# A change to a kernel

A Trainium2 kernel in raw Bass for eight cores. Each change is traced through the code before it is run; then its result is given, and at the end why.

## The inputs

From the reference program:

~~~python
kernel_name = 'mk_seq_postln_d1_jaxref_1024_683f3a'
def setup_inputs(seed: int = 0):
    np.random.seed(seed)
    _w = jnp.asarray
    def _L0_attn_setup():
        import jax, jax.numpy as jnp
        import numpy as np
        DIM = 1024
        NUM_HEADS = 16
        NUM_KV_HEADS = 2
        HEAD_DIM = DIM // NUM_HEADS
        REPEATS = NUM_HEADS // NUM_KV_HEADS
        WINDOW = 256
        HALF = WINDOW // 2
        BATCH, SEQ = (2, 2048)
        key = jax.random.key(seed)
        ks = jax.random.split(key, 9)
        sc = 1.0 / np.sqrt(DIM)
        return {'x': jax.random.normal(ks[0], (BATCH, SEQ, DIM), jnp.float32), 'Wq': jax.random.normal(ks[1], (DIM, NUM_HEADS * HEAD_DIM), jnp.float32) * sc, 'bq': jax.random.normal(ks[2], (NUM_HEADS * HEAD_DIM,), jnp.float32) * 0.01, 'Wk': jax.random.normal(ks[3], (DIM, NUM_KV_HEADS * HEAD_DIM), jnp.float32) * sc, 'bk': jax.random.normal(ks[4], (NUM_KV_HEADS * HEAD_DIM,), jnp.float32) * 0.01, 'Wv': jax.random.normal(ks[5], (DIM, NUM_KV_HEADS * HEAD_DIM), jnp.float32) * sc, 'bv': jax.random.normal(ks[6], (NUM_KV_HEADS * HEAD_DIM,), jnp.float32) * 0.01, 'Wo': jax.random.normal(ks[7], (DIM, DIM), jnp.float32) * sc, 'bo': jax.random.normal(ks[8], (DIM,), jnp.float32) * 0.01}
    _L0_attn_in = _L0_attn_setup()
    def _L0_ffn_setup():
        import jax, jax.numpy as jnp
        import numpy as np
        DIM = 1024
        def _reference_tuple_inner(x, W_r, W_k, W_v, mu_r, mu_k):
            B, T, C = x.shape
            x_prev = jnp.concatenate([jnp.zeros((B, 1, C), x.dtype), x[:, :-1, :]], axis=1)
            xr = mu_r * x + (1.0 - mu_r) * x_prev
            xk = mu_k * x + (1.0 - mu_k) * x_prev
            r = jax.nn.sigmoid(jnp.einsum('btc,dc->btd', xr, W_r))
            k = jnp.einsum('btc,dc->btd', xk, W_k)
            k_act = jnp.square(jax.nn.relu(k))
            out = r * jnp.einsum('btc,dc->btd', k_act, W_v)
            new_state = x[:, -1, :]
            return (out, new_state)
        key = jax.random.key(seed)
        ks = jax.random.split(key, 6)
        B, T, C = (8, 2048, DIM)
        x = jax.random.normal(ks[0], (B, T, C), dtype=jnp.float32)
        s = 1.0 / np.sqrt(C)
        W_r = jax.random.uniform(ks[1], (C, C), jnp.float32, -s, s)
        W_k = jax.random.uniform(ks[2], (C, C), jnp.float32, -s, s)
        W_v = jax.random.uniform(ks[3], (C, C), jnp.float32, -s, s)
        mu_r = jax.random.uniform(ks[4], (C,), jnp.float32)
        mu_k = jax.random.uniform(ks[5], (C,), jnp.float32)
        return {'x': x, 'W_r': W_r, 'W_k': W_k, 'W_v': W_v, 'mu_r': mu_r, 'mu_k': mu_k}
    _L0_ffn_in = _L0_ffn_setup()
    _d = {
        "L0_attn_x": _L0_attn_in["x"],
        "L0_attn_Wq": _L0_attn_in["Wq"],
        "L0_attn_bq": _L0_attn_in["bq"],
        "L0_attn_Wk": _L0_attn_in["Wk"],
        "L0_attn_bk": _L0_attn_in["bk"],
        "L0_attn_Wv": _L0_attn_in["Wv"],
        "L0_attn_bv": _L0_attn_in["bv"],
        "L0_attn_Wo": _L0_attn_in["Wo"],
        "L0_attn_bo": _L0_attn_in["bo"],
        "L0_ffn_W_r": _L0_ffn_in["W_r"],
        "L0_ffn_W_k": _L0_ffn_in["W_k"],
        "L0_ffn_W_v": _L0_ffn_in["W_v"],
        "L0_ffn_mu_r": _L0_ffn_in["mu_r"],
        "L0_ffn_mu_k": _L0_ffn_in["mu_k"],
    }
    _x0 = _d["L0_attn_x"]
    _d["L0_attn_x"] = jax.random.normal(jax.random.fold_in(jax.random.key(seed), 1), (4, 4096, 1024), dtype=_x0.dtype)
    del _x0
    return _d
~~~

## The kernel

This version passes the check below. Parts that the changes do not touch are left out, as marked.

~~~python
import numpy as np
import concourse.bass as bass
import concourse.mybir as mybir
from concourse.bass_utils import run_bass_kernel_spmd
from contextlib import ExitStack
F32 = mybir.dt.float32
BF16 = mybir.dt.bfloat16
AF = mybir.ActivationFunctionType
ALU = mybir.AluOpType
D = 1024
KC = 8
B_ = 4
S = 4096
T = 2048
NT = 16
NR = NT + 1
XC = 2368
XO = (0, 448, 960, 1472, 1984)
XW = (448, 512, 512, 512, 384)
VT = (4, 4, 4, 4, 3)
TP = 6
QLO = (191, 0, 0, 0, 0)
QHI = (448, 512, 512, 512, 256)
KB = 320
HSTEP = 16
NSTEP = 8 * NT + 1
HROW = 2
NH = 4
F0 = 59
MIX_SLOTS = ((49, 51, 59, 1), (81, 83, 91, 1), (113, 115, 123, 1), (144, 145, 149, 2))
BIG = 1.0e30
def pos(t, i):
    n = 8 * t + i
    return n + (n >= HSTEP)
def step(n):
    if n == HSTEP:
        return None
    return divmod(n - (n > HSTEP), 8)
def row_tile(a):
    return a if a < HROW else a - 1
def q_group(t):
    return 0 if t < 2 else 1 + (t - 2) // 4
def key_group(t):
    return (t + 3) // 4
def o_slot(a):
    if a <= HROW:
        return (20, 23, 28)[a]
    return pos(row_tile(a), 7) + 8
def zx_slot(a):
    return 13 + 2 * a if a < 2 else o_slot(a - 2) + 5
def av_slot(t, half):
    return pos(t, 4 * half + 3) + 5
TPS = sorted([(pos(t, i) + 3, t, i) for t in range(TP) for i in range(8)]
             + [(HSTEP + 3, None, 0)], key=lambda x: x[0])
TP_INDEX = {(t, i): k for k, (_, t, i) in enumerate(TPS)}
TP_AT = {}
for _n, _t, _i in TPS:
    TP_AT.setdefault(_n, []).append((_t, _i))
AV = sorted([(av_slot(t, h), t, h) for t in range(NT) for h in range(2)] + [(HSTEP + 6, None, 0)],
            key=lambda x: x[0])
AV_INDEX = {(t, h): k for k, (_, t, h) in enumerate(AV)}
AV_AT = {}
for _n, _t, _h in AV:
    AV_AT.setdefault(_n, []).append((_t, _h))
def row_last_av(a):
    return AV_INDEX[(None, 0)] if a == HROW else AV_INDEX[(row_tile(a), 1)]
def row_first_av(a):
    return AV_INDEX[(None, 0)] if a == HROW else AV_INDEX[(row_tile(a), 0)]
def plan_units():
    units, slots = [], {}
    def put(n, u):
        slots.setdefault(n, []).append(len(units))
        units.append(u)
# ... lines 74 to 103 left out
    assert not early
    return units, slots, n
UNITS, SLOT, NUNIT = plan_units()
INDEX = {u: k for k, u in enumerate(UNITS)}
UNIT_SLOT = {k: n for n, us in SLOT.items() for k in us}
NSLOT = NUNIT + 8
BY_ACT = "Kqkr"
ACT_COUNT, DVE_COUNT = [], []
for _u in UNITS:
    ACT_COUNT.append((ACT_COUNT[-1] if ACT_COUNT else 0) + (_u[0] in BY_ACT))
    DVE_COUNT.append((DVE_COUNT[-1] if DVE_COUNT else 0) + (_u[0] not in BY_ACT))
def slot_of(u):
    return UNIT_SLOT[INDEX[u]]
def mix_plan():
    at = {}
    for h, (d, xk, xr, rate) in enumerate(MIX_SLOTS):
        for c in range(2):
            at.setdefault(d + c // rate, []).append(("d", h, c))
        for c in range(8):
            at.setdefault(xk + c // rate, []).append(("xk", h, c))
            at.setdefault(xr + c // rate, []).append(("xr", h, c))
        at.setdefault(prev_slot(h), []).append(("prev", h, 0))
    return at
def prev_slot(h):
    _, _, xr, rate = MIX_SLOTS[h]
    return xr + 8 // rate
MIX = mix_plan()
def y_slot(a):
    n = o_slot(a) + 5
    t = row_tile(a)
    if a > HROW and t >= 4:
        n = max(n, prev_slot(t // 4 - 1) + 1 + t % 4)
    return n
def build_nc():
    nc = bass.Bass("TRN2", target_bir_lowering=False)
    st = ExitStack()
    def dram(name, shape, kind="ExternalInput"):
        return nc.dram_tensor(name, shape, F32, kind=kind)
    def sb(name, shape, dt=BF16):
        return st.enter_context(nc.sbuf_tensor(name, shape, dt))
    def sem(name):
        return st.enter_context(nc.semaphore(name))
# ... lines 146 to 163 left out
    w16o = sb("w16o", [128, KC, D])
    w16r = sb("w16r", [128, KC, D])
    w16kf = sb("w16kf", [128, KC, D])
    w16vf = sb("w16vf", [128, KC, D])
    qy = sb("qy", [128, NT, 8, 128])
# ... lines 169 to 175 left out
    ao = sb("ao", [128, 2, 8, 128])
# ... lines 177 to 179 left out
    zb = sb("zb", [128, 2, D], F32)
    junk = sb("junk", [128, D])
    bo16 = sb("bo16", [1, D])
    ones1 = sb("ones1", [1, 128])
# ... lines 184 to 190 left out
    rall = sb("rall", [128, 2, 16], F32)
    shal = sb("shal", [128, 2], F32)
    st1 = sb("st1", [128, 2, 12], F32)
    st2 = sb("st2", [128, 2, 12], F32)
    mhalf = sb("mhalf", [128, 1], F32)
    psc = st.enter_context(nc.psum_tensor("psc", [128, 4, 512], F32))
    po = st.enter_context(nc.psum_tensor("po", [128, 2, 256], F32))
    ptp = st.enter_context(nc.psum_tensor("ptp", [128, 1024], BF16))
    pm = st.enter_context(nc.psum_tensor("pm", [128, 2, 512], F32))
    def xt(g, kc, lo, hi):
        return bufx[:, g % 2, kc * XW[g] + lo:kc * XW[g] + hi]
    w16k = early[:, 0:1024].rearrange("p (a b) -> p a b", b=128)
    w16v = early[:, 1024:2048].rearrange("p (a b) -> p a b", b=128)
    q0 = early[:, 2048:2048 + 8 * 257].rearrange("p (a b) -> p a b", b=257)
    dif = early[:, 0:4096].rearrange("p (a b) -> p a b", b=512)
    xk = bufx[:, 1, :].rearrange("p (a b) -> p a b", b=512)
    xr = bufx[:, 0, :].rearrange("p (a b) -> p a b", b=512)
    kact = bufq[:, 0:4, :].rearrange("p a (b c) -> p (a b) c", c=512)
    th = [bufq[:, 4 + 2 * h:6 + 2 * h, :].bitcast(F32).rearrange("p a b -> p (a b)") for h in range(2)]
    bq_s, bk_s = cols[:, 0:8], cols[:, 8:9]
    m_lo, m_hi = cols[:, 10:11], cols[:, 11:12]
    mur_s, muk_s = cols[:, 12:20], cols[:, 20:28]
    d_cols, d_mask, d_ident, d_bo = sem("d_cols"), sem("d_mask"), sem("d_ident"), sem("d_bo")
    d_wk, d_wv, d_wo = sem("d_wk"), sem("d_wv"), sem("d_wo")
    d_wr, d_wkf, d_wvf = sem("d_wr"), sem("d_wkf"), sem("d_wvf")
    d_wq = [sem("d_wq%d" % j) for j in range(8)]
# ... lines 217 to 219 left out
    d_out = [sem("d_out%d" % j) for j in range(2)]
    d_pt = [sem("d_pt%d" % j) for j in range(4)]
    d_bv = sem("d_bv")
    d_yT = [sem("d_yT%d" % j) for j in range(4)]
    d_yh = sem("d_yh")
    s_qk, s_mm, s_av, s_tp, s_c = sem("s_qk"), sem("s_mm"), sem("s_av"), sem("s_tp"), sem("s_c")
    s_cst, s_mx, s_rc, s_nm = sem("s_cst"), sem("s_mx"), sem("s_rc"), sem("s_nm")
    s_rch, s_nmh, s_qh = sem("s_rch"), sem("s_nmh"), sem("s_qh")
    s_te = sem("s_te")
    s_ed, s_z2, s_pc, s_d, s_mix = sem("s_ed"), sem("s_z2"), sem("s_pc"), sem("s_d"), sem("s_mix")
    s_ex, s_ea, s_ao, s_sq1 = sem("s_ex"), sem("s_ea"), sem("s_ao"), sem("s_sq1")
    s_y, s_ka, s_sq2, s_o = sem("s_y"), sem("s_ka"), sem("s_sq2"), sem("s_o")
    s_p, s_ln1, s_ln2 = sem("s_p"), sem("s_ln1"), sem("s_ln2")
    def tensor(e):
        def masked(n, x, g, s, kind):
            edges = psc[64 * s:64 * s + 64, 2 * (n % 2) + x, 0:KB] \
                .rearrange("p (c w) -> p c w", w=64)[:, 0:5:4, :]
            return e.matmul(edges, ident[64 * g:64 * g + 64, 64 * g:64 * g + 64], mask[64 * g:64 * g + 64, kind, :, :],
                            start=False, stop=True, tile_position=(64 * g, 64 * s), skip_group_check=True)
        def scores(n):
            if n >= 2:
                e.wait_ge(s_ex, n - 1)
            if n == HSTEP:
                e.wait_ge(s_qh, 1)
# ... lines 244 to 247 left out
                for g in range(2):
                    mm = masked(n, 0, g, g, 1)
                mm.then_inc(s_qk, 1)
                return
            t, i = step(n)
            if i == 0:
                e.wait_ge(s_ea, ACT_COUNT[INDEX[("K", key_group(t), 0)]])
            if t in (0, 2, 6, 10, 14):
                e.wait_ge(s_ea, ACT_COUNT[INDEX[("q", q_group(t), i)]])
            for x in range(2):
                for g in range(2):
# ... lines 259 to 266 left out
                                  start=True, stop=False, tile_position=(64 * g, 64 * s),
                                  skip_group_check=True)
            for x in range(2):
                for g in range(2):
                    mm = masked(n, x, g, g ^ x, 0)
            mm.then_inc(s_qk, 1)
        def unit(u):
            kind, a, b = UNITS[u]
            bank = u % 2
            if u >= 2:
                if UNITS[u - 2][0] in BY_ACT:
                    e.wait_ge(s_ea, ACT_COUNT[u - 2])
                else:
                    e.wait_ge(s_ed, DVE_COUNT[u - 2])
            if kind == "K":
                if a >= 1:
                    e.wait_ge(d_xt[a], 64)
                else:
                    e.wait_ge(d_wk, 16)
                for kc in range(KC):
                    if a == 0 and kc % 2 == 0:
                        e.wait_ge(d_x0[kc // 2], 16)
                    mm = e.matmul(pm[:, bank, 0:XW[a]], w16k[:, kc, :], xt(a, kc, 0, XW[a]),
                                  start=(kc == 0), stop=(kc == KC - 1))
            elif kind == "V":
                if a == 0:
                    e.wait_ge(d_wv, 16)
                    for kc in range(KC):
                        e.matmul(pm[64:128, bank, 0:128], xt(0, kc, 0, 64), w16v[:, kc, :],
                                 start=(kc == 0), stop=(kc == KC - 1), tile_position=(0, 64))
                for j in range(a == 0, VT[a]):
                    lo = 128 * j - 64 * (a == 0)
                    for kc in range(KC):
                        mm = e.matmul(pm[:, bank, 128 * j:128 * j + 128], xt(a, kc, lo, lo + 128),
                                      w16v[:, kc, :], start=(kc == 0), stop=(kc == KC - 1))
            elif kind == "q":
                if a == 0:
                    e.wait_ge(d_wq[b], 16)
                for kc in range(KC):
                    mm = e.matmul(pm[:, bank, 0:QHI[a] - QLO[a]],
                                  bufq[:, b, 128 * kc:128 * kc + 128],
                                  xt(a, kc, QLO[a], QHI[a]),
                                  start=(kc == 0), stop=(kc == KC - 1))
            elif kind == "o":
                if b == 0:
                    e.wait_ge(s_ao, row_last_av(a) + 1)
                if a == 0 and b == 0:
                    e.wait_ge(d_wo, 128)
                    e.wait_ge(d_bo, 16)
                    e.wait_ge(s_cst, 1)
                for kc in range(KC):
                    e.matmul(pm[:, bank, :], ao[:, a % 2, kc, :], w16o[:, kc, 512 * b:512 * b + 512],
                             start=(kc == 0), stop=False)
                mm = e.matmul(pm[:, bank, :], ones1[:, :], bo16[:, 512 * b:512 * b + 512],
                              start=False, stop=True)
            elif kind == "k":
                if a == 0 and b == 0:
                    e.wait_ge(d_wkf, 128)
                for kc in range(KC):
                    if b == 0:
                        e.wait_ge(s_mix, 16 * a + kc + 1)
                    mm = e.matmul(pm[:, bank, :], w16kf[:, kc, 128 * b:128 * b + 128], xk[:, kc, :],
                                  start=(kc == 0), stop=(kc == KC - 1))
            elif kind == "r":
                h, t = divmod(a, 4)
                if a == 0 and b == 0:
                    e.wait_ge(d_wr, 128)
                if t == 0 and b == 0:
                    e.wait_ge(s_mix, 16 * h + 16)
                for kc in range(KC):
                    mm = e.matmul(pm[:, bank, :], xr[:, kc, 128 * t:128 * t + 128],
                                  w16r[:, kc, 512 * b:512 * b + 512],
                                  start=(kc == 0), stop=(kc == KC - 1))
            else:
                h, t = divmod(a, 4)
                if t == 0 and b == 0:
                    e.wait_ge(s_ka, 8 * h + 8)
                if a == 0 and b == 0:
                    e.wait_ge(d_wvf, 128)
                for kc in range(KC):
                    mm = e.matmul(pm[:, bank, :], kact[:, kc, 128 * t:128 * t + 128],
                                  w16vf[:, kc, 512 * b:512 * b + 512],
                                  start=(kc == 0), stop=(kc == KC - 1))
            mm.then_inc(s_mm, 1)
        def p_chunks(t, i):
            k = TP_INDEX[(t, i)]
            if k >= 1:
                e.wait_ge(s_te, k)
            if t is None:
                e.wait_ge(s_nmh, 1)
            else:
                e.wait_ge(s_nm, 4 * t + i // 2 + 1)
            p = ph if t is None else p16[:, i, :]
            for c in range(3 if t is None else 5):
                mm = e.transpose(ptp[:, 128 * c:128 * c + 128], p[:, 128 * c:128 * c + 128], ident[:, :])
            mm.then_inc(s_tp, 1)
        def values(t, half):
            if AV_INDEX[(t, half)] >= 1:
                e.wait_ge(s_ao, AV_INDEX[(t, half)])
            if t < TP:
                e.wait_ge(s_te, TP_INDEX[(t, 4 * half + 3)] + 1)
            else:
                e.wait_ge(d_pt[2 * half], 16 * (t - TP + 1))
                e.wait_ge(d_pt[2 * half + 1], 16 * (t - TP + 1))
            if half == 0:
                e.wait_ge(s_ed, DVE_COUNT[INDEX[("V", min((t + 3) // 4, 4), 0)]])
            pairs = slice(4 * half, 4 * half + 4)
            for x in range(2):
                for k in range(2):
                    for g in range(2):
                        s = g ^ x
                        e.matmul(po[64 * g:64 * g + 64, x, :],
                                 v16[:, t + 1 + x + k, 64 * g:64 * g + 64],
                                 pt[:, pairs, 3 * x + k, 64 * s:64 * s + 64],
                                 start=(k == 0), stop=False,
                                 tile_position=(0, 64 * g), skip_group_check=True)
                if x == 1:
                    e.wait_ge(s_c, AV_INDEX[(t, half)] + (AV_INDEX[(t, half)] < AV_INDEX[(None, 0)]))
                for g in range(2):
                    s = g ^ x
                    mm = e.matmul(po[64 * g:64 * g + 64, x, :],
                                  v16[64 * x:64 * x + 64, t + 3 - 2 * x, 64 * g:64 * g + 64],
                                  pt[64 * x:64 * x + 64, pairs, 2, 64 * s:64 * s + 64],
                                  start=False, stop=True,
                                  tile_position=(64 * x, 64 * g), skip_group_check=True)
                if x == 0:
                    mm.then_inc(s_c, 1)
            mm.then_inc(s_av, 1)
        def values_halo():
            e.wait_ge(s_ao, AV_INDEX[(None, 0)])
            e.wait_ge(s_te, TP_INDEX[(None, 0)] + 1)
            for k in range(2):
                for g in range(2):
                    e.matmul(po[64 * g:64 * g + 64, 0, 0:8], v16[:, 1 + k, 64 * g:64 * g + 64],
                             pth[:, 1 + k, 64 * g:64 * g + 64:8],
                             start=(k == 0), stop=False,
                             tile_position=(0, 64 * g), skip_group_check=True)
            for g in range(2):
                mm = e.matmul(po[64 * g:64 * g + 64, 0, 0:8], v16[64:128, 0, 64 * g:64 * g + 64],
                              pth[64:128, 0, 64 * g:64 * g + 64:8],
                              start=False, stop=True,
                              tile_position=(64, 64 * g), skip_group_check=True)
            mm.then_inc(s_av, 1)
        for u in SLOT[-1]:
            unit(u)
        e.wait_ge(d_mask, 16)
        e.wait_ge(d_ident, 16)
        scores(0)
        for n in range(NSLOT):
            if n + 1 < NSTEP:
# ... lines 417 to 426 left out
    def scalar(e):
        e.add_instruction(mybir.InstLoadActFuncSet(
            name=nc.get_next_instruction_name(), act_func_set_id=0, ins=[], outs=[]))
        def exps(n):
            if n == HSTEP:
                e.wait_ge(s_mx, n + 1)
                e.activation(ph[:, 64:384], psc[:, 2 * (n % 2), 0:KB], AF.Exp,
                             bias=nmax[:, n % 4, 0:1],
                             accum_out=shal[:, 0:1]).then_inc(s_ex, 1)
                return
            t, i = step(n)
            if 1 <= t <= TP and i % 2 == 0:
                e.wait_ge(s_tp, TP_INDEX[(t - 1, i + 1)] + 1)
            elif t > TP and i % 2 == 0:
                e.wait_ge(d_pt[i // 2], 16 * (t - TP))
            e.wait_ge(s_mx, n + 1)
            for x in range(2):
                a = e.activation(p16[:, i, KB * x:KB * x + KB], psc[:, 2 * (n % 2) + x, 0:KB], AF.Exp,
                                 bias=nmax[:, n % 4, x:x + 1],
                                 accum_out=sall[:, t % 2, 2 * i + x:2 * i + x + 1])
            a.then_inc(s_ex, 1)
        def evac(u):
            kind, a, b = UNITS[u]
            if kind not in BY_ACT:
                return
            src = pm[:, u % 2, :]
            e.wait_ge(s_mm, u + 1)
            if kind == "K":
                if a == 0:
                    e.wait_ge(s_cst, 1)
                dst = k16[:, XO[a]:XO[a] + XW[a]]
                if a == 0:
                    e.activation(dst[:, 0:192], src[:, 0:192], AF.Identity, bias=bkm[:, 0:1])
                    e.activation(dst[:, 192:448], src[:, 192:448], AF.Identity,
                                 bias=bk_s).then_inc(s_ea, 1)
                elif a == 4:
                    e.activation(dst[:, 0:256], src[:, 0:256], AF.Identity, bias=bk_s)
                    e.activation(dst[:, 256:384], src[:, 256:384], AF.Identity,
                                 bias=bkm[:, 1:2]).then_inc(s_ea, 1)
                else:
                    e.activation(dst, src, AF.Identity, bias=bk_s).then_inc(s_ea, 1)
            elif kind == "q":
                if a == 0:
                    if b == 0:
                        e.wait_ge(d_cols, 16)
                    e.activation(q0[:, b, :], src[:, 0:257], AF.Identity,
                                 bias=bq_s[:, b:b + 1]).then_inc(s_ea, 1)
                else:
                    w = QHI[a]
                    t0 = 2 + 4 * (a - 1)
                    e.activation(qy[:, t0:t0 + w // 128, b, :],
                                 src[:, 0:w].rearrange("p (t c) -> p t c", c=128),
                                 AF.Identity, bias=bq_s[:, b:b + 1]).then_inc(s_ea, 1)
            elif kind == "k":
                e.activation(krelu[:, b % 2, :], src, AF.Relu).then_inc(s_ea, 1)
            else:
                if a == 0 and b == 0:
                    e.wait_ge(s_mm, INDEX[("q", 4, 7)] + 1)
                if a >= 2 and b == 0:
                    e.wait_ge(s_ed, DVE_COUNT[INDEX[("v", a - 2, 1)]])
                e.activation(th[a % 2][:, 512 * b:512 * b + 512], src, AF.Tanh,
                             scale=0.5).then_inc(s_ea, 1)
        def square(h, dc):
            e.wait_ge(s_ea, ACT_COUNT[INDEX[("k", h, dc)]])
            if h >= 1 and dc == 0:
                e.wait_ge(s_mm, INDEX[("v", 4 * h - 1, 1)] + 1)
            if h == 0 and dc == 0:
                e.wait_ge(s_mm, INDEX[("q", 4, 7)] + 1)
            e.activation(kact[:, dc, :], krelu[:, dc % 2, :], AF.Square).then_inc(s_ka, 1)
        def ao_out(t, half):
            k = AV_INDEX[(t, half)]
# ... lines 498 to 501 left out
            if t is None:
                e.activation(ao[:, a % 2, :, :],
                             po[:, 0, 0:8].unsqueeze(2).broadcast_to([128, 8, 128]),
                             AF.Copy).then_inc(s_ao, 1)
                return
            e.activation(ao[:, a % 2, 4 * half:4 * half + 4, :].rearrange("p i (x q) -> p x i q", q=64),
                         po[:, :, :].rearrange("p x (i q) -> p x i q", q=64),
                         AF.Copy).then_inc(s_ao, 1)
        def y_place(a):
            return junk[:, :] if a == HROW else qy[:, row_tile(a), :, :].rearrange("p a b -> p (a b)")
        for u in SLOT[-1]:
            evac(u)
        for n in range(NSLOT):
# ... lines 515 to 521 left out
            for a in range(NR):
                if n == o_slot(a) + 2:
                    e.wait_ge(s_ed, DVE_COUNT[INDEX[("o", a, 1)]])
                    e.activation(y_place(a), zx[:, a % 2, :], AF.Square,
                                 scale=1.0 / 32.0, accum_out=st1[:, a % 2, 2:3]).then_inc(s_sq1, 1)
                if n == o_slot(a) + 4:
                    e.wait_ge(s_ln1, a + 1)
                    e.activation(y_place(a), zx[:, a % 2, :], AF.Identity, scale=st1[:, a % 2, 8:9],
                                 bias=st1[:, a % 2, 9:10]).then_inc(s_y, 1)
            for r in range(NT):
                if n == slot_of(("v", r, 1)) + 1:
                    e.wait_ge(s_z2, r + 1)
                    e.activation(junk[:, :], zb[:, r % 2, :], AF.Square,
                                 scale=1.0 / 32.0, accum_out=st2[:, r % 2, 2:3]).then_inc(s_sq2, 1)
                if n == slot_of(("v", r, 1)) + 3:
                    e.wait_ge(s_ln2, r + 1)
                    e.activation(zb[:, r % 2, :], zb[:, r % 2, :], AF.Identity,
                                 scale=st2[:, r % 2, 8:9],
                                 bias=st2[:, r % 2, 9:10]).then_inc(s_o, 1)
            for u in SLOT.get(n, ()):
                evac(u)
    def vector(e):
        e.memset(mhalf[:, :], -0.5)
        e.memset(ones1[:, :], 1.0)
        e.memset(ph[:, 0:64], 0.0)
        e.wait_ge(d_cols, 16)
        e.tensor_tensor(bkm[:, 0:1], bk_s, m_lo, ALU.mult)
        e.tensor_tensor(bkm[:, 1:2], bk_s, m_hi, ALU.mult).then_inc(s_cst, 1)
        def maxima(n):
            e.wait_ge(s_qk, n + 1)
            b = 1 if n == HSTEP else 2
            e.tensor_reduce(nmax[:, n % 4, 0:b], psc[:, 2 * (n % 2):2 * (n % 2) + b, 0:KB],
                            mybir.AxisListType.X, ALU.max, negate=True).then_inc(s_mx, 1)
        def recip(t, j):
            e.wait_ge(s_ex, pos(t, 2 * j + 1) + 1)
            e.reciprocal(rall[:, t % 2, 4 * j:4 * j + 4], sall[:, t % 2, 4 * j:4 * j + 4]).then_inc(s_rc, 1)
        def norm(t, j, i):
            if i % 2 == 0:
                e.wait_ge(s_rc, 4 * t + j + 1)
            for x in range(2):
                p = p16[:, i, KB * x:KB * x + KB]
                op = e.tensor_scalar(p, p, rall[:, t % 2, 2 * i + x:2 * i + x + 1], None, ALU.mult)
            if i % 2 == 1:
                op.then_inc(s_nm, 1)
        def norm_halo():
            e.wait_ge(s_ex, HSTEP + 1)
            e.reciprocal(shal[:, 1:2], shal[:, 0:1]).then_inc(s_rch, 1)
            e.wait_ge(s_rch, 1)
            e.tensor_scalar(ph[:, 64:384], ph[:, 64:384], shal[:, 1:2], None, ALU.mult).then_inc(s_nmh, 1)
        def evac(u):
            kind, a, b = UNITS[u]
            if kind in BY_ACT:
                return
            src = pm[:, u % 2, :]
            e.wait_ge(s_mm, u + 1)
            if kind == "V":
                def rows(p0, j0, j1, m):
                    w = 128 * (j1 - j0)
                    return e.scalar_tensor_tensor(
                        v16[p0:128, 4 * a + j0:4 * a + j1, :],
                        bv_b[p0:128, :].unsqueeze(1).broadcast_to([128 - p0, j1 - j0, 128]), m,
                        src[p0:128, 128 * j0:128 * j0 + w].rearrange("p (j d) -> p j d", d=128),
                        ALU.mult, ALU.add)
                if a == 0:
                    e.wait_ge(d_bv, 16)
                    rows(64, 0, 1, m_lo[64:128, :])
                    rows(0, 1, 2, m_lo)
                    rows(0, 2, 4, 1.0).then_inc(s_ed, 1)
                elif a == 4:
                    rows(0, 0, 2, 1.0)
                    rows(0, 2, 3, m_hi).then_inc(s_ed, 1)
                else:
                    rows(0, 0, 4, 1.0).then_inc(s_ed, 1)
            elif kind == "o":
                z = zx[:, a % 2, 512 * b:512 * b + 512]
                if b == 0:
                    e.wait_ge(d_xres[a % 2], 16 * (a // 2 + 1))
                e.scalar_tensor_tensor(z, src, 1.0, z, ALU.mult, ALU.add,
                                       accum_out=st1[:, a % 2, b:b + 1]).then_inc(s_ed, 1)
            else:
                e.wait_ge(s_ea, ACT_COUNT[INDEX[("r", a, b)]])
                if a >= 2 and b == 0:
                    e.wait_ge(d_out[a % 2], 16 * (a // 2))
                e.scalar_tensor_tensor(zb[:, a % 2, 512 * b:512 * b + 512],
                                       th[a % 2][:, 512 * b:512 * b + 512], 1.0, src,
                                       ALU.add, ALU.mult).then_inc(s_ed, 1)
                if b == 1:
                    e.wait_ge(s_ed, DVE_COUNT[u])
                    e.scalar_tensor_tensor(zb[:, a % 2, :], zb[:, a % 2, :], 0.5,
                                           qy[:, a, :, :].rearrange("p a b -> p (a b)"),
                                           ALU.mult, ALU.add,
                                           accum_out=st2[:, a % 2, 0:1]).then_inc(s_z2, 1)
        def mix(op, h, c):
            if op == "d":
# ... lines 616 to 627 left out
            else:
                if op == "xk" and c in (0, 4):
                    e.wait_ge(s_d, 2 * h + 1 + c // 4)
                if c == 0:
                    last = [("q", 3, 7), ("k", h - 1, 7)] if op == "xk" else [("q", 4, 7), ("r", 4 * h - 1, 1)]
                    e.wait_ge(s_mm, INDEX[last[h >= 1]] + 1)
                dst, mu = (xk, muk_s) if op == "xk" else (xr, mur_s)
                e.scalar_tensor_tensor(dst[:, c, :], dif[:, c, :], mu[:, c:c + 1],
                                       yT[:, c, 15:527], ALU.mult, ALU.add).then_inc(s_mix, 1)
        def p_out(t, i):
            k = TP_INDEX[(t, i)]
            e.wait_ge(s_tp, k + 1)
            if t is not None and t >= 1:
                e.wait_ge(s_av, AV_INDEX[(t - 1, i // 4)] + 1)
            dst = pth if t is None else pt[:, i, :, :]
            last = 3 if t is None else 5
            e.tensor_copy(dst[:, :, :], ptp[:, 0:128 * last].rearrange("p (c q) -> p c q", q=128)).then_inc(s_te, 1)
        maxima(0)
        for n in range(NSLOT):
            if n + 1 < NSTEP:
                maxima(n + 1)
            for t, i in TP_AT.get(n - 1, ()):
                p_out(t, i)
            for t in range(NT):
                for j in range(4):
                    if n == pos(t, 2 * j + 1) + 1:
# ... lines 654 to 657 left out
            if n == HSTEP - 4:
                e.wait_ge(s_ea, ACT_COUNT[INDEX[("q", 0, 7)]])
                e.tensor_copy(qh[:, :].rearrange("p (i r) -> p i r", r=8),
                              q0[:, :, 0:1].broadcast_to([128, 8, 8])).then_inc(s_qh, 1)
# ... lines 662 to 667 left out
    def gpsimd(e):
        def x_piece(g, j):
            w = 2 * XW[g]
            e.dma_start(bufx[:, g % 2, w * j:w * j + w], xt_in[g].ap()[j]) \
                .then_inc(d_x0[j] if g == 0 else d_xt[g], 16)
        def wq_piece(j):
            e.dma_start(bufq[:, j, :], wq_in.ap()[j]).then_inc(d_wq[j], 16)
# ... lines 675 to 689 left out
        def small(ins):
            nonlocal n_p
            n_p += 1
            ins.then_inc(s_p, 1)
            e.wait_ge(s_p, n_p)
        def mean(stat, two):
            more = stat[:, 1:2] if two else 0.0
            small(e.tensor_scalar(stat[:, 4:5], stat[:, 0:1], more, -1.0 / D, ALU.add, ALU.mult))
            small(e.tensor_scalar(stat[:, 5:6], stat[:, 4:5], stat[:, 4:5], -1e-5, ALU.mult, ALU.add))
        def rstd(stat, masked, done):
            small(e.tensor_tensor(stat[:, 7:8], stat[:, 2:3], stat[:, 5:6], ALU.subtract))
            if masked:
                small(e.tensor_tensor(stat[:, 10:11], stat[:, 7:8], mhalf[:, :], ALU.pow))
                small(e.tensor_tensor(stat[:, 8:9], stat[:, 10:11], m_lo, ALU.mult))
            else:
                small(e.tensor_tensor(stat[:, 8:9], stat[:, 7:8], mhalf[:, :], ALU.pow))
            e.tensor_tensor(stat[:, 9:10], stat[:, 4:5], stat[:, 8:9], ALU.mult).then_inc(done, 1)
        e.wait_ge(s_cst, 1)
        for n in range(NSLOT):
# ... lines 709 to 718 left out
            if 23 <= n < 31:
                e.dma_start(w16kf[:, n - 23, :], wkf_in.ap()[n - 23]).then_inc(d_wkf, 16)
            if 34 <= n < 38:
                if n == 34:
                    e.wait_ge(s_mm, INDEX[("q", 2, 7)] + 1)
                x_piece(4, n - 34)
            if 38 <= n < 46:
                e.dma_start(w16r[:, n - 38, :], wr_in.ap()[n - 38]).then_inc(d_wr, 16)
            if 47 <= n < 55:
                e.dma_start(w16vf[:, n - 47, :], wvf_in.ap()[n - 47]).then_inc(d_wvf, 16)
            for a in range(NR):
                if n == o_slot(a) + 2:
                    e.wait_ge(s_ed, DVE_COUNT[INDEX[("o", a, 1)]])
                    mean(st1[:, a % 2, :], True)
                    e.wait_ge(s_sq1, a + 1)
                    rstd(st1[:, a % 2, :], a == HROW, s_ln1)
            for r in range(NT):
                if n == slot_of(("v", r, 1)) + 1:
                    e.wait_ge(s_z2, r + 1)
                    mean(st2[:, r % 2, :], False)
                    e.wait_ge(s_sq2, r + 1)
                    rstd(st2[:, r % 2, :], False, s_ln2)
    def sync(e):
        e.dma_start(cols[:, :], cols_in.ap()).then_inc(d_cols, 16)
        e.dma_start(bv_b[:, :], bv_in.ap()).then_inc(d_bv, 16)
        def p_transpose(t, j):
            e.wait_ge(s_nm, 4 * t + j + 1)
            if t >= 1:
                e.wait_ge(s_av, AV_INDEX[(t - 1, j // 2)] + 1)
            e.dma_start(pt[:, 2 * j:2 * j + 2, :, :].rearrange("p a c q -> p (a c) q"),
                        p16[:, 2 * j:2 * j + 2, :].rearrange("p a b -> p (a b)"),
                        transpose=True).then_inc(d_pt[j], 16)
        def y_transpose(a):
            e.wait_ge(s_y, a + 1)
            if a == HROW:
                e.dma_start(yT[:, :, 0:16], junk[0:16, :], transpose=True).then_inc(d_yh, 16)
                return
            h, t = divmod(row_tile(a), 4)
            if h >= 1 and t == 0:
                e.wait_ge(s_pc, h)
            e.dma_start(yT[:, :, 16 + 128 * t:144 + 128 * t],
                        qy[:, row_tile(a), :, :].rearrange("p a b -> p (a b)"),
                        transpose=True).then_inc(d_yT[t], 16)
        def residual(a):
            if a >= 2:
                e.wait_ge(s_y, a - 1)
            e.dma_start(zx[:, a % 2, :], xres.ap()[128 * a:128 * a + 128, :]).then_inc(d_xres[a % 2], 16)
        for n in range(NSLOT):
            for a in range(NR):
                if n == zx_slot(a):
                    residual(a)
            for t in range(TP, NT):
                for j in range(4):
                    if n == pos(t, 2 * j + 1) + 2:
                        p_transpose(t, j)
            for a in range(NR):
                if n == y_slot(a):
                    y_transpose(a)
            for r in range(NT):
                if n == slot_of(("v", r, 1)) + 4:
                    e.wait_ge(s_o, r + 1)
                    e.dma_start(out.ap()[128 * r:128 * r + 128, :], zb[:, r % 2, :]) \
                        .then_inc(d_out[r % 2], 16)
        e.wait_ge(d_out[0], 16 * NT // 2)
        e.wait_ge(d_out[1], 16 * NT // 2)
    with nc.Block() as block:
        @block.sync
        def _(e):
            sync(e)
        @block.gpsimd
        def _(e):
            gpsimd(e)
        @block.tensor
        def _(e):
            tensor(e)
        @block.scalar
        def _(e):
            scalar(e)
        @block.vector
        def _(e):
            vector(e)
# ... lines 800 to 802 left out
_NC_CACHE = None
def _get_nc():
    global _NC_CACHE
    if _NC_CACHE is None:
        _NC_CACHE = build_nc()
    return _NC_CACHE
def _by_chunks(w):
    return np.ascontiguousarray(w.reshape(KC, 128, w.shape[1]))
def _rows_first(w):
    n = w.shape[1]
    return np.ascontiguousarray(w.reshape(KC, 128, n).transpose(1, 0, 2))
# ... lines 814 to 825 left out
    shared = dict(
        wq=np.ascontiguousarray(wq.reshape(128, KC, 8, 128).transpose(2, 0, 1, 3)).reshape(8, 128, D),
        wk=_rows_first(np.asarray(L0_attn_Wk, np.float32)).reshape(128, D),
        wv=_rows_first(np.asarray(L0_attn_Wv, np.float32)).reshape(128, D),
        wo=_by_chunks(np.asarray(L0_attn_Wo, np.float32)[order, :]),
        wr=_by_chunks(np.asarray(L0_ffn_W_r, np.float32).T),
# ... lines 832 to 840 left out
    for core in range(8):
        b, h = divmod(core, 2)
        t0 = h * T
        lo = t0 - 192
# ... lines 845 to 865 left out
def kernel(**inputs):
    in_maps = _host_inputs(**inputs)
    nc = _get_nc()
    res = run_bass_kernel_spmd(nc, in_maps, core_ids=list(range(8)))
    full = np.empty((B_, S, D), dtype=np.float32)
    for core in range(8):
        b, h = divmod(core, 2)
        full[b, h * T:(h + 1) * T, :] = np.asarray(res.results[core]["out"])
    return full
~~~

## The check

Each version is built for the chip and then run in the instruction-level simulator with its race detector on. The run must end, and the outputs must be finite and agree with the reference within bounds. A version can fail by a data race, a semaphore race, a deadlock, NaN or inf, wrong values, a read of memory that it has not written, or a refusal by the build. The simulator fills memory that was never written with NaN and refuses most reads of bytes that still belong to an earlier tile.

## Change 1, to the kernel above

~~~diff
--- before.py
+++ after.py
@@ -19,6 +19,7 @@
 XW = (448, 512, 512, 512, 384)
 VT = (4, 4, 4, 4, 3)
 TP = 6
+WARM = (44, 3, 6, 5)
 QLO = (191, 0, 0, 0, 0)
 QHI = (448, 512, 512, 512, 256)
 KB = 320
@@ -107,6 +108,7 @@
 INDEX = {u: k for k, u in enumerate(UNITS)}
 UNIT_SLOT = {k: n for n, us in SLOT.items() for k in us}
 NSLOT = NUNIT + 8
+TAIL = min(u for n, us in SLOT.items() if n > NSTEP for u in us)
 BY_ACT = "Kqkr"
 ACT_COUNT, DVE_COUNT = [], []
 for _u in UNITS:
@@ -194,8 +196,8 @@
     st2 = sb("st2", [128, 2, 12], F32)
     mhalf = sb("mhalf", [128, 1], F32)
     psc = st.enter_context(nc.psum_tensor("psc", [128, 4, 512], F32))
-    po = st.enter_context(nc.psum_tensor("po", [128, 2, 256], F32))
-    ptp = st.enter_context(nc.psum_tensor("ptp", [128, 1024], BF16))
+    po = st.enter_context(nc.psum_tensor("po", [128, 2, 512], F32))
+    ptp = po[:, 1, :].bitcast(BF16)
     pm = st.enter_context(nc.psum_tensor("pm", [128, 2, 512], F32))
     def xt(g, kc, lo, hi):
         return bufx[:, g % 2, kc * XW[g] + lo:kc * XW[g] + hi]
@@ -207,6 +209,12 @@
     xr = bufx[:, 0, :].rearrange("p (a b) -> p a b", b=512)
     kact = bufq[:, 0:4, :].rearrange("p a (b c) -> p (a b) c", c=512)
     th = [bufq[:, 4 + 2 * h:6 + 2 * h, :].bitcast(F32).rearrange("p a b -> p (a b)") for h in range(2)]
+    po_warm = po[:, 0, :]
+    def po_x(t, x):
+        return po[:, 0, 256 * x:256 * x + 256] if t < TP else po[:, x, 0:256]
+    def place(u):
+        k = (u - TAIL) % 4
+        return pm[:, u % 2, :] if u < TAIL or k < 2 else psc[:, k - 2, :]
     bq_s, bk_s = cols[:, 0:8], cols[:, 8:9]
     m_lo, m_hi = cols[:, 10:11], cols[:, 11:12]
     mur_s, muk_s = cols[:, 12:20], cols[:, 20:28]
@@ -225,10 +233,11 @@
     s_qk, s_mm, s_av, s_tp, s_c = sem("s_qk"), sem("s_mm"), sem("s_av"), sem("s_tp"), sem("s_c")
     s_cst, s_mx, s_rc, s_nm = sem("s_cst"), sem("s_mx"), sem("s_rc"), sem("s_nm")
     s_rch, s_nmh, s_qh = sem("s_rch"), sem("s_nmh"), sem("s_qh")
-    s_te = sem("s_te")
+    s_te, s_wz = sem("s_te"), sem("s_wz")
     s_ed, s_z2, s_pc, s_d, s_mix = sem("s_ed"), sem("s_z2"), sem("s_pc"), sem("s_d"), sem("s_mix")
     s_ex, s_ea, s_ao, s_sq1 = sem("s_ex"), sem("s_ea"), sem("s_ao"), sem("s_sq1")
     s_y, s_ka, s_sq2, s_o = sem("s_y"), sem("s_ka"), sem("s_sq2"), sem("s_o")
+    s_oh = sem("s_oh")
     s_p, s_ln1, s_ln2 = sem("s_p"), sem("s_ln1"), sem("s_ln2")
     def tensor(e):
         def masked(n, x, g, s, kind):
@@ -270,14 +279,19 @@
                 for g in range(2):
                     mm = masked(n, x, g, g ^ x, 0)
             mm.then_inc(s_qk, 1)
+        def warm(n):
+            for _ in range(n):
+                e.matmul(po_warm, junk[:, 0:128], junk[:, 128:640], start=True, stop=True)
         def unit(u):
             kind, a, b = UNITS[u]
-            bank = u % 2
-            if u >= 2:
-                if UNITS[u - 2][0] in BY_ACT:
-                    e.wait_ge(s_ea, ACT_COUNT[u - 2])
+            last = u - (4 if u >= TAIL + 4 else 2)
+            if TAIL + 2 <= u < TAIL + 4:
+                e.wait_ge(s_ex, NSTEP)
+            elif u >= 2:
+                if UNITS[last][0] in BY_ACT:
+                    e.wait_ge(s_ea, ACT_COUNT[last])
                 else:
-                    e.wait_ge(s_ed, DVE_COUNT[u - 2])
+                    e.wait_ge(s_ed, DVE_COUNT[last])
             if kind == "K":
                 if a >= 1:
                     e.wait_ge(d_xt[a], 64)
@@ -285,25 +299,29 @@
                     e.wait_ge(d_wk, 16)
                 for kc in range(KC):
                     if a == 0 and kc % 2 == 0:
+                        if kc:
+                            warm(WARM[1])
                         e.wait_ge(d_x0[kc // 2], 16)
-                    mm = e.matmul(pm[:, bank, 0:XW[a]], w16k[:, kc, :], xt(a, kc, 0, XW[a]),
+                    mm = e.matmul(place(u)[:, 0:XW[a]], w16k[:, kc, :], xt(a, kc, 0, XW[a]),
                                   start=(kc == 0), stop=(kc == KC - 1))
             elif kind == "V":
                 if a == 0:
                     e.wait_ge(d_wv, 16)
                     for kc in range(KC):
-                        e.matmul(pm[64:128, bank, 0:128], xt(0, kc, 0, 64), w16v[:, kc, :],
+                        e.matmul(place(u)[64:128, 0:128], xt(0, kc, 0, 64), w16v[:, kc, :],
                                  start=(kc == 0), stop=(kc == KC - 1), tile_position=(0, 64))
                 for j in range(a == 0, VT[a]):
                     lo = 128 * j - 64 * (a == 0)
                     for kc in range(KC):
-                        mm = e.matmul(pm[:, bank, 128 * j:128 * j + 128], xt(a, kc, lo, lo + 128),
+                        mm = e.matmul(place(u)[:, 128 * j:128 * j + 128], xt(a, kc, lo, lo + 128),
                                       w16v[:, kc, :], start=(kc == 0), stop=(kc == KC - 1))
             elif kind == "q":
                 if a == 0:
+                    if b < 2:
+                        warm(WARM[2 + b])
                     e.wait_ge(d_wq[b], 16)
                 for kc in range(KC):
-                    mm = e.matmul(pm[:, bank, 0:QHI[a] - QLO[a]],
+                    mm = e.matmul(place(u)[:, 0:QHI[a] - QLO[a]],
                                   bufq[:, b, 128 * kc:128 * kc + 128],
                                   xt(a, kc, QLO[a], QHI[a]),
                                   start=(kc == 0), stop=(kc == KC - 1))
@@ -315,9 +333,9 @@
                     e.wait_ge(d_bo, 16)
                     e.wait_ge(s_cst, 1)
                 for kc in range(KC):
-                    e.matmul(pm[:, bank, :], ao[:, a % 2, kc, :], w16o[:, kc, 512 * b:512 * b + 512],
+                    e.matmul(place(u), ao[:, a % 2, kc, :], w16o[:, kc, 512 * b:512 * b + 512],
                              start=(kc == 0), stop=False)
-                mm = e.matmul(pm[:, bank, :], ones1[:, :], bo16[:, 512 * b:512 * b + 512],
+                mm = e.matmul(place(u), ones1[:, :], bo16[:, 512 * b:512 * b + 512],
                               start=False, stop=True)
             elif kind == "k":
                 if a == 0 and b == 0:
@@ -325,7 +343,7 @@
                 for kc in range(KC):
                     if b == 0:
                         e.wait_ge(s_mix, 16 * a + kc + 1)
-                    mm = e.matmul(pm[:, bank, :], w16kf[:, kc, 128 * b:128 * b + 128], xk[:, kc, :],
+                    mm = e.matmul(place(u), w16kf[:, kc, 128 * b:128 * b + 128], xk[:, kc, :],
                                   start=(kc == 0), stop=(kc == KC - 1))
             elif kind == "r":
                 h, t = divmod(a, 4)
@@ -334,7 +352,7 @@
                 if t == 0 and b == 0:
                     e.wait_ge(s_mix, 16 * h + 16)
                 for kc in range(KC):
-                    mm = e.matmul(pm[:, bank, :], xr[:, kc, 128 * t:128 * t + 128],
+                    mm = e.matmul(place(u), xr[:, kc, 128 * t:128 * t + 128],
                                   w16r[:, kc, 512 * b:512 * b + 512],
                                   start=(kc == 0), stop=(kc == KC - 1))
             else:
@@ -344,7 +362,7 @@
                 if a == 0 and b == 0:
                     e.wait_ge(d_wvf, 128)
                 for kc in range(KC):
-                    mm = e.matmul(pm[:, bank, :], kact[:, kc, 128 * t:128 * t + 128],
+                    mm = e.matmul(place(u), kact[:, kc, 128 * t:128 * t + 128],
                                   w16vf[:, kc, 512 * b:512 * b + 512],
                                   start=(kc == 0), stop=(kc == KC - 1))
             mm.then_inc(s_mm, 1)
@@ -371,26 +389,35 @@
             if half == 0:
                 e.wait_ge(s_ed, DVE_COUNT[INDEX[("V", min((t + 3) // 4, 4), 0)]])
             pairs = slice(4 * half, 4 * half + 4)
-            for x in range(2):
+            if t == TP and half == 0:
+                e.wait_ge(s_te, len(TPS))
+            def whole(x):
                 for k in range(2):
                     for g in range(2):
                         s = g ^ x
-                        e.matmul(po[64 * g:64 * g + 64, x, :],
+                        e.matmul(po_x(t, x)[64 * g:64 * g + 64, :],
                                  v16[:, t + 1 + x + k, 64 * g:64 * g + 64],
                                  pt[:, pairs, 3 * x + k, 64 * s:64 * s + 64],
                                  start=(k == 0), stop=False,
                                  tile_position=(0, 64 * g), skip_group_check=True)
-                if x == 1:
-                    e.wait_ge(s_c, AV_INDEX[(t, half)] + (AV_INDEX[(t, half)] < AV_INDEX[(None, 0)]))
+            def shared(x):
                 for g in range(2):
                     s = g ^ x
-                    mm = e.matmul(po[64 * g:64 * g + 64, x, :],
+                    mm = e.matmul(po_x(t, x)[64 * g:64 * g + 64, :],
                                   v16[64 * x:64 * x + 64, t + 3 - 2 * x, 64 * g:64 * g + 64],
                                   pt[64 * x:64 * x + 64, pairs, 2, 64 * s:64 * s + 64],
                                   start=False, stop=True,
                                   tile_position=(64 * x, 64 * g), skip_group_check=True)
-                if x == 0:
-                    mm.then_inc(s_c, 1)
+                return mm
+            whole(0)
+            if t < TP:
+                shared(0).then_inc(s_c, 1)
+                whole(1)
+                e.wait_ge(s_c, AV_INDEX[(t, half)] + (AV_INDEX[(t, half)] < AV_INDEX[(None, 0)]))
+            else:
+                whole(1)
+                shared(0)
+            mm = shared(1)
             mm.then_inc(s_av, 1)
         def values_halo():
             e.wait_ge(s_ao, AV_INDEX[(None, 0)])
@@ -407,6 +434,8 @@
                               start=False, stop=True,
                               tile_position=(64, 64 * g), skip_group_check=True)
             mm.then_inc(s_av, 1)
+        e.wait_ge(s_wz, 1)
+        warm(WARM[0])
         for u in SLOT[-1]:
             unit(u)
         e.wait_ge(d_mask, 16)
@@ -449,7 +478,7 @@
             kind, a, b = UNITS[u]
             if kind not in BY_ACT:
                 return
-            src = pm[:, u % 2, :]
+            src = place(u)
             e.wait_ge(s_mm, u + 1)
             if kind == "K":
                 if a == 0:
@@ -505,7 +534,8 @@
                              AF.Copy).then_inc(s_ao, 1)
                 return
             e.activation(ao[:, a % 2, 4 * half:4 * half + 4, :].rearrange("p i (x q) -> p x i q", q=64),
-                         po[:, :, :].rearrange("p x (i q) -> p x i q", q=64),
+                         (po[:, 0, :].rearrange("p (x i q) -> p x i q", x=2, q=64) if t < TP
+                          else po[:, :, 0:256].rearrange("p x (i q) -> p x i q", q=64)),
                          AF.Copy).then_inc(s_ao, 1)
         def y_place(a):
             return junk[:, :] if a == HROW else qy[:, row_tile(a), :, :].rearrange("p a b -> p (a b)")
@@ -529,18 +559,27 @@
                     e.activation(y_place(a), zx[:, a % 2, :], AF.Identity, scale=st1[:, a % 2, 8:9],
                                  bias=st1[:, a % 2, 9:10]).then_inc(s_y, 1)
             for r in range(NT):
-                if n == slot_of(("v", r, 1)) + 1:
+                if r == NT - 1:
+                    for b in range(2):
+                        if n == slot_of(("v", r, b)) + 1:
+                            e.wait_ge(s_z2, r + 1 + b)
+                            e.activation(junk[:, 512 * b:512 * b + 512], zb[:, r % 2, 512 * b:512 * b + 512],
+                                         AF.Square, scale=1.0 / 32.0,
+                                         accum_out=st2[:, r % 2, 10 + b:11 + b]).then_inc(s_sq2, 1)
+                elif n == slot_of(("v", r, 1)) + 1:
                     e.wait_ge(s_z2, r + 1)
                     e.activation(junk[:, :], zb[:, r % 2, :], AF.Square,
                                  scale=1.0 / 32.0, accum_out=st2[:, r % 2, 2:3]).then_inc(s_sq2, 1)
                 if n == slot_of(("v", r, 1)) + 3:
                     e.wait_ge(s_ln2, r + 1)
-                    e.activation(zb[:, r % 2, :], zb[:, r % 2, :], AF.Identity,
+                    w = 512 if r == NT - 1 else D
+                    e.activation(zb[:, r % 2, 0:w], zb[:, r % 2, 0:w], AF.Identity,
                                  scale=st2[:, r % 2, 8:9],
                                  bias=st2[:, r % 2, 9:10]).then_inc(s_o, 1)
             for u in SLOT.get(n, ()):
                 evac(u)
     def vector(e):
+        e.memset(junk[:, 0:640], 0.0).then_inc(s_wz, 1)
         e.memset(mhalf[:, :], -0.5)
         e.memset(ones1[:, :], 1.0)
         e.memset(ph[:, 0:64], 0.0)
@@ -572,7 +611,7 @@
             kind, a, b = UNITS[u]
             if kind in BY_ACT:
                 return
-            src = pm[:, u % 2, :]
+            src = place(u)
             e.wait_ge(s_mm, u + 1)
             if kind == "V":
                 def rows(p0, j0, j1, m):
@@ -605,7 +644,14 @@
                 e.scalar_tensor_tensor(zb[:, a % 2, 512 * b:512 * b + 512],
                                        th[a % 2][:, 512 * b:512 * b + 512], 1.0, src,
                                        ALU.add, ALU.mult).then_inc(s_ed, 1)
-                if b == 1:
+                if a == NT - 1:
+                    e.wait_ge(s_ed, DVE_COUNT[u])
+                    e.scalar_tensor_tensor(zb[:, a % 2, 512 * b:512 * b + 512],
+                                           zb[:, a % 2, 512 * b:512 * b + 512], 0.5,
+                                           qy[:, a, 4 * b:4 * b + 4, :].rearrange("p a b -> p (a b)"),
+                                           ALU.mult, ALU.add,
+                                           accum_out=st2[:, a % 2, b:b + 1]).then_inc(s_z2, 1)
+                elif b == 1:
                     e.wait_ge(s_ed, DVE_COUNT[u])
                     e.scalar_tensor_tensor(zb[:, a % 2, :], zb[:, a % 2, :], 0.5,
                                            qy[:, a, :, :].rearrange("p a b -> p (a b)"),
@@ -644,6 +690,11 @@
             e.tensor_copy(dst[:, :, :], ptp[:, 0:128 * last].rearrange("p (c q) -> p c q", q=128)).then_inc(s_te, 1)
         maxima(0)
         for n in range(NSLOT):
+            if n == slot_of(("v", NT - 1, 1)) + 3:
+                r = NT - 1
+                e.wait_ge(s_ln2, NT)
+                e.tensor_scalar(zb[:, r % 2, 512:1024], zb[:, r % 2, 512:1024], st2[:, r % 2, 8:9],
+                                st2[:, r % 2, 9:10], ALU.mult, ALU.add).then_inc(s_oh, 1)
             if n + 1 < NSTEP:
                 maxima(n + 1)
             for t, i in TP_AT.get(n - 1, ()):
@@ -734,9 +785,12 @@
                     rstd(st1[:, a % 2, :], a == HROW, s_ln1)
             for r in range(NT):
                 if n == slot_of(("v", r, 1)) + 1:
-                    e.wait_ge(s_z2, r + 1)
-                    mean(st2[:, r % 2, :], False)
-                    e.wait_ge(s_sq2, r + 1)
+                    e.wait_ge(s_z2, r + 1 + (r == NT - 1))
+                    mean(st2[:, r % 2, :], r == NT - 1)
+                    e.wait_ge(s_sq2, r + 1 + (r == NT - 1))
+                    if r == NT - 1:
+                        small(e.tensor_tensor(st2[:, r % 2, 2:3], st2[:, r % 2, 10:11],
+                                              st2[:, r % 2, 11:12], ALU.add))
                     rstd(st2[:, r % 2, :], False, s_ln2)
     def sync(e):
         e.dma_start(cols[:, :], cols_in.ap()).then_inc(d_cols, 16)
@@ -777,10 +831,17 @@
             for r in range(NT):
                 if n == slot_of(("v", r, 1)) + 4:
                     e.wait_ge(s_o, r + 1)
+                    if r == NT - 1:
+                        for b in range(2):
+                            if b == 1:
+                                e.wait_ge(s_oh, 1)
+                            e.dma_start(out.ap()[128 * r:128 * r + 128, 512 * b:512 * b + 512],
+                                        zb[:, r % 2, 512 * b:512 * b + 512]).then_inc(d_out[r % 2], 16)
+                        continue
                     e.dma_start(out.ap()[128 * r:128 * r + 128, :], zb[:, r % 2, :]) \
                         .then_inc(d_out[r % 2], 16)
         e.wait_ge(d_out[0], 16 * NT // 2)
-        e.wait_ge(d_out[1], 16 * NT // 2)
+        e.wait_ge(d_out[1], 16 * NT // 2 + 16)
     with nc.Block() as block:
         @block.sync
         def _(e):
~~~

### Trace

**Step 1. The hunks in order.**
- `WARM`, `TAIL`: constants; `TAIL` is the first unit whose slot exceeds `NSTEP` = 129.
- PSUM: `po` grows to two banks; `ptp` becomes a BF16 view of `po` bank 1; `psc` (4) and `pm` (2) stay.
- Helpers `po_warm` (bank 0), `po_x`, `place(u)` (`pm`, or `psc` banks 0 and 1 in the tail).
- Semaphores `s_wz`, `s_oh`.
- `tensor`: `warm` matmuls on `junk`; new bank waits in `unit`; `place(u)` as every unit's output; `values` reordered and `s_c` restricted to `t < TP`.
- `scalar`: `evac` and `ao_out` sources; the last tile's square and affine split.
- `vector`: `junk` memset; `evac` source; tile 15 finished per half; half an affine at the end.
- `gpsimd`: tile 15 statistics. `sync`: two last stores and the final count.

**Step 2. PSUM space and views.** `psc` 4 banks, `po` 2, `pm` 2: eight, exactly all. `po[:, 1, :]` is 512 fp32 = 2048 bytes, so the BF16 view has 1024 columns; `p_chunks` uses at most 5·128 = 640. Transposes keep a BF16 output for a BF16 input. Legal.

**Step 3. Does bank 1 serve two owners at once?** For `t < TP`, `po_x` is `po[:, 0, 256*x:256*x+256]`, bank 0 only; the halo also stays in bank 0. For t ≥ 6, x = 1 goes to bank 1. Before that, `if t == TP and half == 0: e.wait_ge(s_te, len(TPS))` waits for 49. `TPS` has 6·8+1 = 49 entries and each `p_out` increments once, after reading `ptp`. All transposes and their reads are thus over. Can that wait hang? The last transpose is slot pos(5,7)+3 = 49+3 = 52, read in slot 53; values(6,0) is slot pos(6,3)+5 = 52+5 = 57. Its reader needs `s_av` only of tile 4. No cycle.

**Step 4. Accumulation bits in the shared bank 0, t < 6.** `whole(0)` starts a group, `shared(0)` finishes it, and only then does `whole(1)` use start, which clears the bank's bits in those quadrants. The x = 0 data is kept, as the Trainium skill's PSUM page says bits and not data are cleared, and group 0 adds no more. The two g groups lie in different quadrants. `shared(1)` adds to bits that `whole(1)` set. Right sums.

For t ≥ 6 both groups are open together, but in separate banks, so neither start touches the other.

**Step 5. Row tiles into one bank.** `shared(0)` has tile_position row 0 and `shared(1)` row 64. For t < 6 the wait `s_c` stands between them. Its value: tile 0 half 0 has index 0, waits 1; the halo is index 4 (slot 22, after 8, 12, 16, 20); tile 2 half 0 is index 5 and waits 5, being the fifth increment. Tile 5 half 1 is index 12 and waits 12. Every later user has no wait and no increment. For t ≥ 6 the two row tiles write banks 0 and 1, so no same-bank pair remains between them. `whole` spans all rows. Does `s_av` on the last `shared(1)` matmul cover `shared(0)`? The TensorE page of the Trainium skill states that matmuls finish in program order, row tiles included. Covered.

**Step 6. `ao_out` layout.** For t < 6, bank 0's 512 columns split as (x 2, i 4, q 64), the order in which `po_x` and `pairs` wrote them. For t ≥ 6, `po[:, :, 0:256]` gives x from the bank. Both match the destination. Its waits are left out.

**Step 7. Warm matmuls.** `e.memset(junk[:, 0:640], 0.0).then_inc(s_wz, 1)` writes all that is read (0:128 and 128:640), and the tensor queue waits for it. Output [128,512] fp32 is one bank. Trips: 44 at start, 3 before kc = 2, 4, 6 of K 0, then 6 and 5 before q(0,0) and q(0,1). scores(1) needs q(0,1), so all precede values(0,0) in slot 8. The open K group is in `pm`, another bank. First printed later write of `junk` is the halo square at slot 30; it waits for `s_ed` of o(2,1), which follows `s_mm` of a matmul issued after the warms. Ordered.

**Step 8. Tail banks.** With u = TAIL and TAIL+1, `place` gives the two `pm` banks by parity and waits for u-2, the last owner. TAIL+2 and TAIL+3 take `psc` 0 and 1 under `s_ex` ≥ 129; steps number 129, each increments once, and each exp follows its maximum. From TAIL+4 on, u-4 has the same k and so the same bank; for TAIL+6 that is TAIL+2. Evacuation uses the same `place(u)`. Is some operand protected only by the old u-2 wait? ao by `s_ao`, xk and xr by `s_mix` and `s_mm`, `kact` by `s_ka` and `s_mm`, `th` by `s_ed` and `s_ea`: explicit. The order inside `plan_units` is left out; counts on `s_mm` need it to be slot order.

**Step 9. Tile 15 halves.** DVE at b = 0 waits `d_out[1]` ≥ 112 (seven stores), then writes half 0, self-waits on `s_ed`, adds the matching half of `qy` (blocks 4b..4b+3 = columns 512b..), and gives `s_z2` 16; b = 1 gives 17. ACT waits 16, then 17, squaring each half into columns 10 and 11 of 12, giving `s_sq2` 16 and 17. GPSIMD waits 17 both times; `mean` with two = True adds columns 0 and 1; columns 10+11 go to 2 under `small`, which waits for completion. Columns 0 and 1 were last read for tile 13, before its store. Values are right.

Does ACT's earlier block at v(15,0)+1 hang? Its data needs tile 13's store, whose ACT step is at v(13,1)+3. The units v(14,0), v(14,1) and the r units lie between; with one unit a slot that step comes first. Slot packing is left out, a small residue.

**Step 10. Ending.** ACT normalises columns 0:512, DVE 512:1024, both after `s_ln2` ≥ 16, which follows both squares and the column 8 and 9 writes. Pointer scalars are both fp32. Sync stores half 0 after `s_o` 16, half 1 after `s_oh` 1. `d_out[1]` receives 9 increments of 16 = 144, and the final wait is 128+16 = 144. Nothing hangs or leaves early. The slot v(15,1)+4 lies below `NSLOT`.

**Step 11. Weighing.** No fault was found. The riskiest new access is values(6,0) writing `po` bank 1, formerly the transposes' bank; `e.wait_ge(s_te, len(TPS))` closes it. What remains is left-out slot packing and `ao_out` waits. The forecast is that the version passes.

Verdict before the run: it passes the check (chance of passing: 88 in 100).

### Result

The version passed the check. It also gave the right result on a Trainium2 chip.

## Why change 1 passed

A near version failed with a data race:

~~~text
PsumBankConflict: PSUM bank conflict (core 0): DVE READ(pm) and the earlier PE WRITE(pm) both use PSUM bank 7, partitions 0-31, and nothing orders them: the earlier instruction is PE instruction #2945 and engine DVE is only synchronized with PE instructions through #2925.
Prior Instruction I-4254 :  PE Matmult out=[dt.float32@pm_set+512:[[1024, 128], [1, 512]]] in=[dt.bfloat16@bufx_set+7680:[[8192, 128], [1, 512]], dt.bfloat16@w16kf_set+7808:[[8192, 128], [1, 128]]] start_tensor_calc=False stop_tensor_calc=True tile_size=(128, 128) tile_position=(0, 0)  update:S[s_mm]++1
[cut]
~~~

From that version to this one:

~~~diff
--- before.py
+++ after.py
@@ -214,6 +214,6 @@
         return po[:, 0, 256 * x:256 * x + 256] if t < TP else po[:, x, 0:256]
     def place(u):
-        k = (u - TAIL) % 4 if u >= TAIL else u % 2
-        return pm[:, (k + TAIL) % 2, :] if k < 2 else psc[:, k - 2, :]
+        k = (u - TAIL) % 4
+        return pm[:, u % 2, :] if u < TAIL or k < 2 else psc[:, k - 2, :]
     bq_s, bk_s = cols[:, 0:8], cols[:, 8:9]
     m_lo, m_hi = cols[:, 10:11], cols[:, 11:12]
~~~

The likeliest break is the seam where units stop alternating over two `pm` banks and start rotating over four. At `u = TAIL` and `TAIL+1` the tensor queue still waits only for the evacuation of `u - 2`, so that unit must be the bank's last owner. `return pm[:, u % 2, :] if u < TAIL or k < 2 else psc[:, k - 2, :]` makes it so: parity runs straight across the seam.

The near version placed earlier units at `(u % 2 + TAIL) % 2`. With an even `TAIL` the two versions would place every unit alike, so, as one failed and the other passed, `TAIL` is odd. That flips the earlier units, while tail units in `pm` keep `u % 2`. `TAIL-1` and `TAIL` then both land in `pm` bank 1, yet the wait covers `TAIL-2`, in bank 0.

The message fits: a `k` unit's last matmul writes `pm_set+512`, the second `pm` bank, and a DVE read of that bank is synchronized with PE only through #2925, before #2945. The message gives neither unit's number, and `plan_units` is left out, but every other reuse of a `pm` bank in the near version is covered by its wait, so the reader is the evacuation of `TAIL-1` and the writer is `TAIL`.

The rule is in the code (one wait per bank reuse) and on the PSUM page: two engines on one bank and quadrant must be ordered.

The trace in hindsight. Step 8 decided it, by taking the `pm` banks "by parity" with `u-2` as last owner.

Two steps hold false words. Step 3: "pos(5,7)+3 = 49+3 = 52, read in slot 53"; `pos(5,7)` is 48, so the transpose is in slot 51 and its read in slot 52. Slot 57 for values(6,0) is right and the finding stands. Step 9: "Columns 0 and 1 were last read for tile 13"; `mean` ran there with `two` False, so only column 0 was read, and column 1 of `st2` is first read for tile 15.

Step 8's `s_mm` order and step 9's unit per slot rested on the left-out `plan_units`, and step 6 left the waits of `ao_out` open; the pass shows no fault from those in this build.

To carry over. When a change enlarges a PSUM bank rotation partway through a unit sequence, compute the bank of the last units before the seam and the first after it, for odd and even starts, and check that each reuse wait names that bank's true last owner.
